# A change to a kernel

A Trainium2 kernel in raw Bass. Each change is traced through the code before it is run; then its result is given, and at the end why.

## The inputs

The reference program's inputs, by name, type and shape:

~~~text
x: float32 [64, 256, 256]
ctx_768: float32 [64, 120, 192]
L0_xattn_Wq: float32 [256, 256]
L0_xattn_Wk: float32 [192, 256]
L0_xattn_Wv: float32 [192, 256]
L0_xattn_Wo: float32 [256, 256]
L0_xattn_bo: float32 [256]
L0_ffn_ln1_g: float32 [256]
L0_ffn_ln1_b: float32 [256]
L0_ffn_w1: float32 [1024, 256]
L0_ffn_b1: float32 [1024]
L0_ffn_ln2_g: float32 [1024]
L0_ffn_ln2_b: float32 [1024]
L0_ffn_w2: float32 [256, 1024]
L0_ffn_b2: float32 [256]
~~~

## The kernel

This version passes the check below. Parts that the changes do not touch are left out, as marked.

~~~python
from contextlib import ExitStack
import numpy as np
import concourse.bass as bass
from concourse import mybir
P = 128
ALU = mybir.AluOpType
ACT = mybir.ActivationFunctionType
AX = mybir.AxisListType
F32 = mybir.dt.float32
F16 = mybir.dt.float16
BF16 = mybir.dt.bfloat16
HEADS = 8
LN_EPS = 1e-5
QMAX = 127.0
CLIP = 1e-5
# ... lines 16 to 19 left out
def live(b, n):
    return not isinstance(b, int) or 0 <= b < n
def after(eng, sem, count):
    if not (isinstance(count, int) and count <= 0):
        eng.wait_ge(sem, count)
def steps(eng, first, last, skew_first, skew_last, body, unroll=2, aside={}):
    skew_last -= (skew_last - skew_first) % unroll
    for i in range(first, skew_first):
        body(i, i % unroll)
        if i in aside:
            aside[i]()
    with eng.Fori(skew_first, skew_last - unroll + 1, unroll) as i:
        for n in range(unroll):
            body(i + n, n)
    for i in range(skew_last, last):
        body(i, i % unroll)
        if i in aside:
            aside[i]()
def xattn_ffn(nc, x, x_t, ctx_t_in, wq, wk, wv, wo, bo, ln1_g, ln1_b, w1, b1, ln2_g, ln2_b, w2, b2, out):
    NB, ROWS, D = x.shape
    KV = ctx_t_in.shape[3]
    F = w1.shape[2]
    T = ROWS // P
    C = D // P
    FC = F // P
    HD = D // HEADS
    HC = HEADS // C
# ... lines 47 to 52 stand in the diff
            return scope.enter_context(nc.sbuf_tensor(name, shape, dt))
        def sem(name):
            return ctx.enter_context(nc.semaphore(name))
        banks = ctx.enter_context(nc.psum_tensor("banks", [P, 8, 512], F32))
        bank = [banks[:, n, :] for n in range(4)]
# ... lines 58 to 60 left out
        ident_b = sb("ident_b", [P, P], BF16)
# ... lines 62 to 64 left out
        spread = sb("spread", [P, C * T, HC, 32], F16)
        part_sel = sb("part_sel", [P, C * T * HC])
        part_sign = sb("part_sign", [P, 1])
        head_map = sb("head_map", [P, T * C, HC])
        head_row = sb("head_row", [P, T * C])
        head_sel = sb("head_sel", [P, T * C, KV], F16)
        wq_c = sb("wq_c", [P, C, D])
        wo_sb = sb("wo_sb", [P, C, D])
        w_kv = sb("w_kv", [P, 3, D])
        bo_bc = sb("bo_bc", [P, D])
        neg_half = sb("neg_half", [P, 2 * T])
# ... lines 76 to 82 stand in the diff
        eps_t = sb("eps_t", [P, T])
        inv_d3 = sb("inv_d3", [P, T])
        inv_f3 = sb("inv_f3", [P, 1])
        hq = sb("hq", [P, NB, T, D], BF16)
        h_dq = sb("h_dq", [P, NB, T])
        bias_row = sb("bias_row", [P, NB, T, NBIAS], BF16)
        wq_load = sem("wq_load")
        s_load = sem("s_load")
        kv_load = sem("kv_load")
        s_sel = sem("s_sel")
# ... lines 93 to 99 stand in the diff
        s_head = sem("s_head")
        wq_sum = sem("wq_sum")
# ... lines 102 to 108 left out
        s_b1 = sem("s_b1")
# ... lines 110 to 112 left out
        xr_loaded = [sem(f"xr_loaded{r}") for r in range(4)]
# ... lines 114 to 139 left out
        xr_done = sem("xr_done")
        x1_done = sem("x1_done")
# ... lines 142 to 145 left out
        h_centred = sem("h_centred")
# ... lines 147 to 176 left out
        xr = sb("xr", [P, 4, T, D])
# ... lines 178 to 185 left out
        w2_sum = sb("w2_sum", [P, D], BF16)
        neg_one = sb("neg_one", [P, P], F16)
# ... lines 188 to 192 left out
        g_r = sb("g_r", [P, 2, T])
        g_max = sb("g_max", [P, 2, T])
        g_cl = sb("g_cl", [P, 2, T])
        g_qs = sb("g_qs", [P, 2, T])
        g_dq = sb("g_dq", [P, 4, T])
        h_inv = sb("h_inv", [P, NB, T])
# ... lines 199 to 204 stand in the diff
        scale_done = sem("scale_done")
        scale_inv = sem("scale_inv")
        split_chain = sem("split_chain")
        ht_ps = sem("ht_ps")
        ht_done = sem("ht_done")
        u_ps = sem("u_ps")
        gelu_done = sem("gelu_done")
# ... lines 212 to 214 left out
        gr_done = sem("gr_done")
        g_centred = sem("g_centred")
        g_affine = sem("g_affine")
        g_maxed = sem("g_maxed")
        g_clipped = sem("g_clipped")
        gqs_done = sem("gqs_done")
        gdq_done = sem("gdq_done")
        gq_done = sem("gq_done")
        gt_ps = sem("gt_ps")
        gt_done = sem("gt_done")
        y2_ps = sem("y2_ps")
        out_done = sem("out_done")
        stored = [sem(f"stored{r}") for r in range(4)]
# ... lines 228 to 232 left out
        ctx_t = sb("ctx_t", [P, 2, 2, KV], scope=early_mem)
        w1_raw = sb("w1_raw", [P, C, F], scope=early_mem)
        w2_raw = sb("w2_raw", [P, FC, D], scope=early_mem)
        b1_row = sb("b1_row", [1, F], scope=early_mem)
        b1_part = sb("b1_part", [1, 3, F], BF16, scope=early_mem)
        wq_sb = sb("wq_sb", [P, C, D], scope=early_mem)
        w_abs = sb("w_abs", [P, 2, 2], scope=early_mem)
        w_inv = sb("w_inv", [P, 2], scope=early_mem)
        early_mem.close()
        ffn_mem = ctx.enter_context(ExitStack())
# ... lines 243 to 249 stand in the diff
        probs = sb("probs", [KV, 2, HC, C, ROWS], scope=late_mem)
        q_t = sb("q_t", [P, 2, C, ROWS], scope=late_mem)
        k_t = sb("k_t", [P, 2, C, KV], scope=late_mem)
        v_sb = sb("v_sb", [KV, 4, D], scope=late_mem)
        o_raw = sb("o_raw", [P, 2, C, ROWS], scope=late_mem)
        late_mem.close()
        res = sb("res", [P, 4, T, D], scope=ffn_mem)
        g_t = sb("g_t", [P, T, FC, P], F16, scope=ffn_mem)
        late_pad = sb("late_pad", [P, 1024], scope=ffn_mem)
        g_dev = sb("g_dev", [P, T, F], BF16, scope=ffn_mem)
        gn_half = gn[:, :, :, :].bitcast(F16)
        gt_p = banks[:, 0:T, :].bitcast(F16).rearrange("p t (f n) -> p t f n", n=P)
        gt_words = banks[:, 0:T, :]
# ... lines 263 to 273 stand in the diff
            return min(b, NB) if isinstance(b, int) else b
        with nc.Block() as block:
# ... lines 276 to 295 stand in the diff
                def load_gains():
                    sp.wait_ge(x_ssq, NB * T)
# ... lines 298 to 304 stand in the diff
                    sp.dma_start(r_rows[b].rearrange("(p t) -> p t", t=T), x_r[:, q, :]).then_inc(r_stored[q], 16)
                def attn(i, n):
                    p, q = n % 2, 1 - n % 2
                    b = i + 3
                    if live(b, NB):
                        after(sp, q_done, b - 1)
                        sp.dma_start(ctx_t[:, q, :, :], ctx_t_in[b]).then_inc(ctx_loaded[q], 16)
                        after(sp, h_centred, b - 5)
                        sp.dma_start(xt[:, q, :, :], x_t[b]).then_inc(xt_loaded[q], 16)
                    b = i + 5
                    if live(b, NB):
                        after(sp, x_ssq, (b - 1) * T)
                        sp.dma_start(x_in[:, q, :, :], x[b].rearrange("(t p) n -> p t n", p=P)).then_inc(x_loaded[q], 16)
                    b = i + 3
                    if isinstance(i, int) and i == -3:
                        store_r(0, 0)
# ... lines 321 to 344 stand in the diff
                    pool.memset(m[:, :], 0.0).then_inc(s_id, 1)
                    pool.wait_ge(s_id, 2 * n + 1)
                    pool.affine_select(out=m[:, :], in_=m[:, :], compare_op=ALU.not_equal, fill=1.0,
# ... lines 348 to 353 stand in the diff
                pool.wait_ge(s_map, 3)
                pool.affine_select(out=head_map[:, :, :], in_=head_map[:, :, :], compare_op=ALU.not_equal, fill=1.0,
                                   base=0, pattern=[[-1, T * C], [-32, HC]], channel_multiplier=1).then_inc(s_map, 1)
                pool.affine_select(out=part_sel[:, :], in_=part_sel[:, :], compare_op=ALU.not_equal, fill=-1.0,
                                   base=-1, pattern=[[-SR, C * T * HC]], channel_multiplier=1).then_inc(s_map, 1)
                for n in range(2):
                    pool.wait_ge(s_map, 5 + n)
                    pool.affine_select(out=spread[:, :, :, :], in_=spread[:, :, :, :], compare_op=ALU.not_equal,
                                       fill=SUM_SCALE, base=-n, pattern=[[-SR, C * T], [-32, HC], [0, 32]],
                                       channel_multiplier=1).then_inc(s_map, 1)
                pool.wait_ge(s_const, N_CONST)
                def bias_here():
                    pool.wait_ge(s_load, 16 * 2)
                def round_weight(m):
# ... lines 368 to 373 stand in the diff
                    k = 5 * m
                    pool.wait_ge(scale_inv, m + 1)
                    pool.tensor_copy(bias_row[:, v, :, 0:3], h_inv[:, v, :].unsqueeze(3).to_broadcast([P, n, T, 3])).then_inc(split_chain, 1)
                    pool.wait_ge(split_chain, k + 1)
                    pool.tensor_tensor(h_res[:, v, :], h_inv[:, v, :], bias_row[:, v, :, 0], ALU.subtract).then_inc(split_chain, 1)
                    pool.wait_ge(split_chain, k + 2)
                    pool.tensor_copy(bias_row[:, v, :, 3:5], h_res[:, v, :].unsqueeze(3).to_broadcast([P, n, T, 2])).then_inc(split_chain, 1)
                    pool.wait_ge(split_chain, k + 3)
# ... lines 382 to 389 stand in the diff
                    pool.tensor_copy(h_dq[:, b, :], h_cl[:, q, :])
                    for t in range(T):
                        last = pool.tensor_scalar(h[:, r, t, :], h[:, r, t, :], h_qs[:, q, t:t + 1], MAGIC,
                                                  ALU.mult, ALU.add)
                    last.then_inc(hq_done, 1)
                def attn(i, n):
                    p, q = n % 2, 1 - n % 2
                    b = i + 3
                    if live(b, NB):
                        pool.wait_ge(x_ssq, b * T + T)
                        pool.tensor_tensor(x_var[:, q, :], x_dev[:, q, :], inv_d3[:, :], ALU.mult).then_inc(r_chain, 1)
                        pool.wait_ge(r_chain, b * 2 + 1)
                        pool.tensor_tensor(x_ve[:, q, :], x_var[:, q, :], eps_t[:, :], ALU.add).then_inc(r_chain, 1)
# ... lines 403 to 413 stand in the diff
                        pool.wait_ge(f_ve_done, b + 1)
                        pool.tensor_tensor(f_r[:, p, :], f_ve[:, p, :], neg_half[:, 0:T], ALU.pow).then_inc(f_r_done, 1)
# ... lines 416 to 418 left out
                def ffn(j, n):
                    p, q = n % 2, 1 - n % 2
                    r3 = (n + 3) % 4
                    b = j - 1
                    if live(b, NB):
                        pool.wait_ge(gqs_done, b + 1)
                        if live(j, NB):
                            pool.wait_ge(g_affine, j * T + T)
                        after(pool, out_done, (b - 3) * T)
                        pool.tensor_tensor(g_dq[:, r3, :], g_cl[:, q, :], w_mean[:, 1:2].to_broadcast([P, T]),
                                           ALU.mult).then_inc(gdq_done, 1)
                        for t in range(T):
                            pool.tensor_scalar(gn[:, q, t, :], gn[:, q, t, :], g_qs[:, q, t:t + 1], MAGIC_H,
                                               ALU.mult, ALU.add).then_inc(gq_done, 1)
                    b = j + 1
                    if live(b, NB):
                        pool.wait_ge(ssq_done, b * T + T)
                        pool.tensor_tensor(g_var[:, q, :], g_ssq[:, q, :], inv_f3[:, 0:1].to_broadcast([P, T]),
                                           ALU.mult).then_inc(gr_chain, 1)
                        pool.wait_ge(gr_chain, b * 2 + 1)
                        pool.tensor_tensor(g_ve[:, q, :], g_var[:, q, :], eps_t[:, :], ALU.add).then_inc(gr_chain, 1)
                        after(pool, g_affine, j * T)
                        pool.wait_ge(gr_chain, b * 2 + 2)
                        pool.tensor_tensor(g_r[:, q, :], g_ve[:, q, :], neg_half[:, 0:T], ALU.pow).then_inc(gr_done, 1)
                    b, r = j - 3, (n + 1) % 4
                    if live(b, NB):
# ... lines 445 to 468 stand in the diff
            @block.vector
            def _(dve):
                dve.memset(ones[:, :], 1.0).then_inc(s_const, 1)
                dve.memset(neg_one[:, :], -HALF_ONE).then_inc(s_const, 1)
# ... lines 473 to 475 left out
                for c in range(C * T):
                    dve.memset(sum_sel[:, c, SR * c:SR * (c + 1)], SUM_SCALE).then_inc(s_const, 1)
                dve.wait_ge(wq_sum, 1)
                dve.wait_ge(wq_load, 16)
                for c in range(C):
                    dve.scalar_tensor_tensor(out=wq_c[:, c, :], in0=bank[1][:, 0:D], scalar=-1.0 / D, in1=wq_sb[:, c, :],
                                             op0=ALU.mult, op1=ALU.add).then_inc(wq_centred, 1)
                dve.wait_ge(s_map, 5)
                dve.tensor_reduce(head_row[:, :], head_map[:, :, :], AX.X, ALU.add).then_inc(s_head, 1)
                dve.tensor_reduce(part_sign[:, :], part_sel[:, :], AX.X, ALU.add).then_inc(s_head, 1)
# ... lines 486 to 495 stand in the diff
                def mean_magnitude():
                    dve.wait_ge(mag_sum, 1)
                    dve.tensor_scalar(w_mean[:, :], bank[2][:, 0:2], 1.0 / (F * D), CLIP, ALU.mult, ALU.max).then_inc(mean_done, 1)
                    dve.wait_ge(mean_done, 1)
                    dve.reciprocal(w_inv[:, :], w_mean[:, :]).then_inc(mean_done, 1)
                def clamp_weight(n):
                    m, part = n // 2, n % 2
                    raw = (w1_raw, w2_raw)[m][:, :, :].rearrange("p a n -> p (a n)")[:, part * C * F // 2:(part + 1) * C * F // 2]
                    dve.wait_ge(w_rounded, m + 1)
                    dve.tensor_scalar(raw, raw, MAGIC - 1.0, MAGIC + 1.0, ALU.max, ALU.min).then_inc(w_clamped, 1)
                def split_bias(n):
                    if n % 2 == 0:
                        after(dve, s_b1, n)
                        dve.wait_ge(b1_load, 16)
                        dve.tensor_copy(b1_part[:, n // 2, :], b1_row[:, :]).then_inc(s_b1, 1)
                    else:
                        dve.wait_ge(s_b1, n)
                        dst = b1_row[:, :] if n == 1 else b1_part[:, 2, :]
# ... lines 514 to 520 left out
                aside = {1: rows_here, W_STEP + 12: mean_magnitude,
# ... lines 522 to 525 left out
                def attn(i, n):
                    p, q = n % 2, 1 - n % 2
                    r1, r2 = (n + 1) % 4, (n + 2) % 4
# ... lines 529 to 556 left out
                    if live(b, NB):
# ... lines 558 to 561 left out
                        for t in range(T):
                            last = dve.scalar_tensor_tensor(out=h[:, r1, t, :], in0=h[:, r1, t, :],
# ... lines 564 to 585 left out
                    if live(b, NB):
                        dve.wait_ge(h_affine, b + 1)
                        dve.tensor_reduce(h_max[:, q, :], h[:, r1, :, :], AX.X, ALU.max,
                                          apply_absolute_value=True).then_inc(h_maxed, 1)
                    b = i - 2
                    if live(b, NB):
                        after(dve, hq_cast, b - 3)
                        for t in range(T):
                            last = dve.scalar_tensor_tensor(out=h[:, r2, t, :], in0=xr[:, r2, t, :],
# ... lines 595 to 603 left out
                    if live(b, NB):
# ... lines 605 to 609 left out
                        dve.reciprocal(h_qs[:, q, :], h_cl[:, q, :]).then_inc(h_scaled, 1)
                    b = i + 2
                    if live(b, NB):
# ... lines 613 to 615 left out
                        dve.tensor_tensor(q_t[:, p, :, :].rearrange("p m (t n) -> p m t n", t=T),
                                          q_p.rearrange("p m (t n) -> p m t n", t=T),
                                          r_bc[:, p, :].rearrange("p (n t) -> p t n", t=T).unsqueeze(1).to_broadcast([P, C, T, P]),
                                          ALU.mult).then_inc(q_done, 1)
                def centre(j, p):
                    dve.wait_ge(gnm_done, j + 1)
                    after(dve, gt_ps, (j - 1) * T)
                    for t in range(T):
                        dve.scalar_tensor_tensor(out=gn[:, p, t, :], in0=g[:, p, t, :], scalar=g_nm[:, p, t:t + 1],
# ... lines 625 to 660 stand in the diff
                    dve.tensor_tensor(xr[:, r, :, :], y_p, xr[:, r, :, :], ALU.add).then_inc(x1_done, 1)
                def invert(b, r):
# ... lines 663 to 665 left out
                    dve.reciprocal(inv_sum[:, p, :], sum_p).then_inc(inv_done, 1)
                def split(b, r):
# ... lines 668 to 670 left out
                    dve.scalar_tensor_tensor(out=inv_part[:, p, :], in0=inv_hi[:, p, :], scalar=part_sign[:, 0:1],
                                             in1=inv_sum[:, p, :], op0=ALU.mult, op1=ALU.add).then_inc(split_done, 1)
# ... lines 673 to 691 left out
                def centre_h(b, r):
                    p = r % 2
                    dve.wait_ge(hq_cast, b - 3)
                    for t in range(T):
                        last = dve.scalar_tensor_tensor(out=h[:, r, t, :], in0=xr[:, r, t, :],
# ... lines 697 to 699 left out
                def affine_h(b, r):
# ... lines 701 to 703 left out
                    for t in range(T):
                        last = dve.scalar_tensor_tensor(out=h[:, r, t, :], in0=h[:, r, t, :],
# ... lines 706 to 709 left out
                    dve.tensor_reduce(h_max[:, p, :], h[:, r, :, :], AX.X, ALU.max,
                                      apply_absolute_value=True).then_inc(h_maxed, 1)
# ... lines 712 to 737 left out
                ffn(1, 1, True)
                statistics(NB - 1, 3)
                affine_h(NB - 2, 2)
                centre_h(NB - 1, 3)
                ffn(2, 2)
# ... lines 743 to 749 stand in the diff
                act.dma_start(w_kv[:, 0, :], wk[0:P, :]).then_inc(kv_load, 16)
                act.dma_start(w_kv[:, 1, :], wv[0:P, :]).then_inc(kv_load, 16)
                act.dma_start(w_kv[0:HALF, 2, :], wk[P:P + HALF, :]).then_inc(kv_load, 16)
                act.dma_start(w_kv[HALF:P, 2, :], wv[P:P + HALF, :]).then_inc(kv_load, 16)
                def place_weight(n):
                    m, part = n // 2, n % 2
                    raw, wt = ((w1_raw, w1_t), (w2_raw, w2_t))[m]
                    cols = slice(part * C * F // 2, (part + 1) * C * F // 2)
                    act.wait_ge(w_clamped, n + 1)
                    act.activation(wt[:, :, :].rearrange("p a n -> p (a n)")[:, cols],
                                   raw[:, :, :].rearrange("p a n -> p (a n)")[:, cols], ACT.Copy, bias=-MAGIC).then_inc(tern_done, 1)
                aside = {W_STEP + 15 + n: (lambda n=n: place_weight(n)) for n in range(4)}
                def cast_rows(b, r):
                    act.wait_ge(hq_done, b + 1)
                    act.activation(hq[:, b, :, :], h[:, r, :, :], ACT.Copy, bias=-MAGIC).then_inc(hq_cast, 1)
# ... lines 765 to 781 left out
                def attn(i, n):
# ... lines 783 to 808 left out
                    if live(b, NB):
# ... lines 810 to 813 left out
                        act.activation(v_sb[:, r, :], v_p, ACT.Copy).then_inc(v_done, 1)
                def deviation(b, t, p):
                    act.wait_ge(gelu_done, b * T + t + 1)
                    act.activation(g_dev[:, t, :], g[:, p, t, :], ACT.Square, scale=-float(F),
                                   bias=g_sum[:, p, t:t + 1], accum_out=g_ssq[:, p, t:t + 1]).then_inc(ssq_done, 1)
                def gelu(b, t, p):
                    act.wait_ge(u_ps, b * T + t + 1)
                    act.activation(g[:, p, t, :], u_p[t], ACT.Gelu, scale=h_dq[:, b, t:t + 1],
                                   accum_out=g_sum[:, p, t:t + 1]).then_inc(gelu_done, 1)
                def deviations(b, p):
                    after(act, gr_chain, (b - 1) * 2 + 1)
                    deviation(b, 0, p)
                    act.wait_ge(gelu_done, b * T + T)
                    act.activation(g_nm[:, p, :], g_sum[:, p, :], ACT.Copy, scale=-1.0 / F).then_inc(gnm_done, 1)
                    deviation(b, 1, p)
                def rows_turned(b, p):
# ... lines 830 to 848 stand in the diff
                        rows_turned(b, q)
                    b = j - 1
                    if live(b, NB):
                        gelus_turned(b)
                steps(act, A0, NB - 2, L0, L1, attn, 4, aside)
# ... lines 854 to 891 left out
            def _(pe):
# ... lines 893 to 908 left out
                def sum_magnitudes():
                    pe.wait_ge(mag_done, 4)
                    pe.wait_ge(q_done, W_STEP + 15)
                    pe.wait_ge(k_done, W_STEP + 15)
                    for n in range(2):
                        last = pe.matmul(bank[2][:, 0:2], ones[:, :], w_abs[:, n, :], start=(n == 0), stop=(n == 1))
                    last.then_inc(mag_sum, 1)
                    pe.wait_ge(mean_done, 1)
                def sum_weights():
                    pe.wait_ge(tern_done, 4)
                    pe.wait_ge(q_done, NB)
                    pe.wait_ge(k_done, NB)
                    for f in range(FC):
# ... lines 922 to 955 stand in the diff
                            pe.wait_ge(x1_done, NB)
                        for t in range(T):
                            pe.wait_ge(gq_done, b * T + t + 1)
                            after(pe, gt_done, (b - 1) * T + t + 1)
                            for f in range(FC):
                                last = pe.transpose(gt_p[:, t, f, :],
                                                    gn_half[:, q, t, 2 * f * P:2 * (f + 1) * P:2], ident_h[:, :])
                            last.then_inc(gt_ps, 1)
                        after(pe, out_done, b * T)
                        if isinstance(b, int) and b == 0:
                            pe.wait_ge(w2_summed, 1)
                        for t in range(T):
                            pe.wait_ge(gt_done, b * T + t + 1)
                            for f in range(FC):
                                pe.matmul(y2_p[:, t, :], g_t[:, t, f, :], w2_t[:, f, :],
                                          start=(f == 0), stop=False)
                            pe.matmul(y2_p[:, t, :], neg_one[:, :], w2_sum[:, :],
                                      start=False, stop=True).then_inc(y2_ps, 1)
                def maxima(b, p):
                    after(pe, probs_done, 4 * (b - 1))
                    pe.wait_ge(q_done, b + 1)
                    pe.wait_ge(k_done, b + 1)
                    for t in range(T):
                        for c in range(C):
                            for j in range(HC):
# ... lines 981 to 993 left out
                def sums(b, p):
                    after(pe, x1_done, b)
                    for c in range(C):
                        for t in range(T):
                            for j in range(HC):
                                last = pe.matmul(sum_p[strip(j), :], sum_sel[0:KV, c * T + t, :],
                                                 probs[:, p, j, c, t * P:(t + 1) * P],
                                                 start=(c == 0 and t == 0), stop=(c == C - 1 and t == T - 1),
                                                 skip_group_check=True)
# ... lines 1003 to 1016 left out
                def scores(b, p):
# ... lines 1018 to 1023 left out
                    for c in range(C):
                        for t in range(T):
                            for j in range(HC):
                                last = pe.matmul(sc_p[:, j, c, t * P:(t + 1) * P], head_sel[strip(j), t * C + c, :],
                                                 nm_t[strip(j), p, :], start=False, stop=(c == C - 1 and t == T - 1),
                                                 skip_group_check=True)
# ... lines 1030 to 1056 left out
                def attn(i, n):
# ... lines 1058 to 1073 left out
                    if live(i - 1, NB):
                        project(i - 1, q)
                steps(pe, A0, NB - 2, L0, L1, attn, 4, aside)
# ... lines 1077 to 1086 stand in the diff
                sum_weights()
                pe.wait_ge(probs_done, 4 * (NB - 1))
# ... lines 1089 to 1115 stand in the diff
       "L0_ffn_ln1_g", "L0_ffn_ln1_b", "w1_t", "L0_ffn_b1", "L0_ffn_ln2_g", "L0_ffn_ln2_b",
       "w2_t", "L0_ffn_b2"]
def laid_out(inputs):
# ... lines 1119 to 1124 left out
    for name, w in (("w1_t", a["L0_ffn_w1"]), ("w2_t", a["L0_ffn_w2"])):
        rows, cols = w.shape[1], w.shape[0]
# ... lines 1127 to 1142 left out
~~~

## The check

Each version is built for the chip and then run in the instruction-level simulator with its race detector on. The run must end, and the outputs must be finite and agree with the reference within bounds. A version can fail by a data race, a semaphore race, a deadlock, NaN or inf, wrong values, a read of memory that it has not written, or a refusal by the build. The simulator fills memory that was never written with NaN and refuses most reads of bytes that still belong to an earlier tile.

## Change 1, to the kernel above

~~~diff
--- before.py
+++ after.py
@@ -47,6 +47,7 @@
     HALF = P // 2
     SCALE = float(HD) ** -0.5
     NBIAS = 6
+    b1_rows = nc.dram_tensor("b1_rows", [NBIAS, F], BF16, kind="Internal").ap()
     r_rows = nc.dram_tensor("r_rows", [NB, ROWS], F32, kind="Internal").ap()
     with ExitStack() as ctx:
         def sb(name, shape, dt=F32, scope=ctx):
@@ -76,7 +77,7 @@
         w1_t = sb("w1_t", [P, C, F], BF16)
         w2_t = sb("w2_t", [P, FC, D], BF16)
         w_mean = sb("w_mean", [P, 2])
-        bias_mov = sb("bias_mov", [NBIAS, F], BF16)
+        bias_mov = sb("bias_mov", [P, 512], BF16)
         g1_bc = sb("g1_bc", [P, D])
         b1n_bc = sb("b1n_bc", [P, D])
         b2_bc = sb("b2_bc", [P, D])
@@ -93,7 +94,10 @@
         w_load = sem("w_load")
         b1_load = sem("b1_load")
         rows_load = sem("rows_load")
+        bias_stored = sem("bias_stored")
         bias_load = sem("bias_load")
+        b2_done = sem("b2_done")
+        strips_done = sem("strips_done")
         s_const = sem("s_const")
         s_id = sem("s_id")
         s_map = sem("s_map")
@@ -199,6 +203,7 @@
         h_res = sb("h_res", [P, NB, T])
         h_res2 = sb("h_res2", [P, NB, T])
         table = sb("table", [P, 1])
+        bias_strip = sb("bias_strip", [P, 2, T, F // 512, 32], BF16)
         gains_loaded = sem("gains_loaded")
         w2_summed = sem("w2_summed")
         w2s_ps = sem("w2s_ps")
@@ -243,7 +248,7 @@
         g2_bc = sb("g2_bc", [P, F], scope=ffn_mem)
         b2n_bc = sb("b2n_bc", [P, F], scope=ffn_mem)
         h_t = sb("h_t", [P, 2, T, C, P], BF16, scope=ffn_mem)
-        bias_st = sb("bias_st", [NBIAS, 2, T, P], BF16, scope=ffn_mem)
+        bias_st = sb("bias_st", [P, 2, P], BF16, scope=ffn_mem)
         g = sb("g", [P, 2, T, F], scope=ffn_mem)
         gn = sb("gn", [P, 2, T, F], scope=ffn_mem)
         late_mem = ExitStack()
@@ -263,11 +268,11 @@
         g_t_words = g_t[:, :, :, :].rearrange("p t f n -> p t (f n)").bitcast(F32)
         y2_p = bank[2].rearrange("p (t n) -> p t n", t=T)
         ht_p = bank[3][:, 0:C * P].bitcast(BF16).rearrange("p (t c n) -> p t c n", t=T, c=C)
-        biast_p = bank[3][0:NBIAS, 512 - 2 * P:512].rearrange("p (t n) -> p t n", t=T)
+        biast_p = bank[3][:, 512 - P:512]
         u_p = [pair_a.rearrange("p a n -> p (a n)"), pair_b.rearrange("p a n -> p (a n)")]
         A0, L0, L1 = -5, 24, NB - 5
         FFN_L0, FFN_L1, FFN_END = 4, NB - 3, NB + 3
-        N_CONST = 6 + C * T
+        N_CONST = 7 + C * T
         SPLIT = (0, (NB - 12) // 2, NB - 12, NB)
         W_STEP = 4
         def left(b):
@@ -276,20 +281,25 @@
             @block.sync
             def _(sp):
                 def load_rows():
-                    for dst, src in ((g1_bc, ln1_g), (b1n_bc, ln1_b)):
+                    for dst, src in ((g1_bc, ln1_g), (b1n_bc, ln1_b), (b2_bc, b2)):
                         sp.dma_start(dst[:, :], src.rearrange("(a n) -> a n", a=1).to_broadcast([P, D])).then_inc(rows_load, 16)
-                def load_late_rows():
+                def load_bias():
                     sp.dma_start(b1_row[:, :], b1.rearrange("(a n) -> a n", a=1)).then_inc(b1_load, 16)
-                    sp.dma_start(b2_bc[:, :], b2.rearrange("(a n) -> a n", a=1).to_broadcast([P, D])).then_inc(w_load, 16)
                 def load_weight(n):
                     part = slice(n % 4 * F * C // 4, (n % 4 + 1) * F * C // 4)
                     raw, src = ((w1_raw, w1), (w2_raw, w2))[n // 4]
                     sp.dma_start(raw[:, :, :].rearrange("p a n -> p (a n)")[:, part],
                                  src.rearrange("p a n -> p (a n)")[:, part]).then_inc(w_load, 16)
+                def store_bias():
+                    sp.wait_ge(s_b1, 4)
+                    for row, parts in ((0, 3), (3, 2), (5, 1)):
+                        sp.dma_start(b1_rows[row:row + parts].rearrange("(a r) n -> a (r n)", a=1),
+                                     b1_part[0:1, 0:parts, :].rearrange("a r n -> a (r n)")).then_inc(bias_stored, 16)
                 def place_bias():
-                    sp.wait_ge(s_b1, 4)
-                    for n, part in enumerate((0, 1, 2, 0, 1, 0)):
-                        sp.dma_start(bias_mov[n:n + 1, :], b1_part[0:1, part, :]).then_inc(bias_load, 16)
+                    sp.wait_ge(bias_stored, 16 * 3)
+                    for k in range(HC):
+                        m = k % 2
+                        sp.dma_start(bias_mov[32 * k:32 * k + NBIAS, :], b1_rows[:, m * 512:(m + 1) * 512]).then_inc(bias_load, 16)
                 def load_last():
                     sp.dma_start(wo_sb[:, :, :], wo.rearrange("(c p) n -> p c n", p=P)).then_inc(s_load, 16)
                     sp.dma_start(bo_bc[:, :], bo.rearrange("(a n) -> a n", a=1).to_broadcast([P, D])).then_inc(s_load, 16)
@@ -298,7 +308,7 @@
                     for dst, src in ((g2_bc, ln2_g), (b2n_bc, ln2_b)):
                         sp.wait_ge(kvq_ps, NB)
                         sp.dma_start(dst[:, :], src.rearrange("(a n) -> a n", a=1).to_broadcast([P, F])).then_inc(gains_loaded, 16)
-                aside = {-3: load_last, 0: load_rows, W_STEP - 1: load_late_rows, W_STEP + 9: place_bias, NB - 1: load_gains}
+                aside = {-3: load_last, 0: load_rows, W_STEP - 1: load_bias, W_STEP + 9: store_bias, W_STEP + 10: place_bias, NB - 1: load_gains}
                 aside.update({W_STEP + n: (lambda n=n: load_weight(n)) for n in range(8)})
                 def store_r(b, q):
                     sp.wait_ge(r_done, b + 1)
@@ -321,24 +331,22 @@
                         store_r(1, 1)
                     elif live(b, NB) and not (isinstance(i, int) and i == -2):
                         store_r(b, q)
-                    b, r = i + 1, (n + 1) % 4
-                    if live(b, NB):
-                        if not live(i + 3, NB):
-                            sp.wait_ge(h_centred, b - 3)
+                    b, r = i, n % 4
+                    if live(b, NB):
                         after(sp, x1_stored[r], (b - r) * 4)
                         sp.dma_start(xr[:, r, :, :], x[b].rearrange("(t p) n -> p t n", p=P)).then_inc(xr_loaded[r], 16)
-                    b, r = i - 2, (n + 2) % 4
-                    if live(b, NB):
-                        sp.wait_ge(x1_done, b + 1)
+                    b, r = i - 3, (n + 1) % 4
+                    if live(b, NB):
+                        sp.wait_ge(b2_done, b + 1)
                         sp.dma_start(out[b].rearrange("(t p) n -> p t n", p=P), xr[:, r, :, :]).then_inc(x1_stored[r], 16)
                     b = i + 3
                     if live(b, NB):
                         sp.wait_ge(r_stored[q], (b - q) * 8 + 16)
                         sp.dma_start(r_bc[:, q, :], r_rows[b].rearrange("(a n) -> a n", a=1).to_broadcast([P, ROWS])).then_inc(r_loaded[q], 16)
-                steps(sp, A0, NB + 2, L0, L1, attn, 4, aside)
+                steps(sp, A0, NB + 3, L0, L1, attn, 4, aside)
                 for r in range(4):
                     sp.wait_ge(x1_stored[r], NB * 4)
-                sp.wait_ge(bias_load, 16 * NBIAS)
+                sp.wait_ge(bias_load, 16 * HC)
             @block.gpsimd
             def _(pool):
                 for n, m in enumerate((ident_h, ident_b)):
@@ -348,6 +356,7 @@
                                        base=0, pattern=[[-1, P]], channel_multiplier=1).then_inc(s_id, 1)
                 for m, value in ((neg_half, -0.5), (eps_t, LN_EPS), (inv_d3, 1.0 / D ** 3), (inv_f3, 1.0 / F ** 3)):
                     pool.memset(m[:, :], value).then_inc(s_const, 1)
+                pool.memset(bias_strip[:, :, :, :, :], 0.0).then_inc(s_const, 1)
                 pool.memset(head_map[:, :, :], 0.0).then_inc(s_map, 1)
                 pool.memset(part_sel[:, :], 0.0).then_inc(s_map, 1)
                 pool.memset(spread[:, :, :, :], 0.0).then_inc(s_map, 1)
@@ -368,6 +377,10 @@
                     raw = (w1_raw, w2_raw)[m]
                     pool.wait_ge(mean_done, 2)
                     pool.tensor_scalar(raw[:, :, :], raw[:, :, :], w_inv[:, m:m + 1], MAGIC, ALU.mult, ALU.add).then_inc(w_rounded, 1)
+                def fill_strips(b, p):
+                    after(pool, ht_ps, b - 1)
+                    pool.tensor_copy(bias_strip[:, p, :, :, 0:NBIAS],
+                                     bias_row[:, b, :, :].unsqueeze(2).to_broadcast([P, T, F // 512, NBIAS])).then_inc(strips_done, 1)
                 def split_scales(m):
                     v = slice(SPLIT[m], SPLIT[m + 1])
                     n = SPLIT[m + 1] - SPLIT[m]
@@ -382,8 +395,21 @@
                     pool.tensor_tensor(h_res2[:, v, :], h_res[:, v, :], bias_row[:, v, :, 3], ALU.subtract).then_inc(split_chain, 1)
                     pool.wait_ge(split_chain, k + 4)
                     pool.tensor_copy(bias_row[:, v, :, 5], h_res2[:, v, :]).then_inc(split_chain, 1)
-                aside = {-1: bias_here, NB - 6: lambda: split_scales(0), NB - 5: lambda: split_scales(1)}
+                def first_strips():
+                    split_scales(1)
+                    pool.wait_ge(split_chain, 10)
+                    fill_strips(0, 0)
+                    fill_strips(1, 1)
+                aside = {-1: bias_here, 1: lambda: pool.wait_ge(rows_load, 16 * 3), NB - 6: lambda: split_scales(0), NB - 5: first_strips}
                 aside.update({W_STEP + 13 + n: (lambda n=n: round_weight(n)) for n in range(2)})
+                def add_bo(b, r):
+                    pool.wait_ge(xr_loaded[r], (b - r) * 4 + 16)
+                    pool.tensor_tensor(xr[:, r, :, :], xr[:, r, :, :], bo_bc[:, :].unsqueeze(1).to_broadcast([P, T, D]),
+                                       ALU.add).then_inc(xr_done, 1)
+                def add_b2(b, r):
+                    pool.wait_ge(h_centred, b + 1)
+                    pool.tensor_tensor(xr[:, r, :, :], xr[:, r, :, :], b2_bc[:, :].unsqueeze(1).to_broadcast([P, T, D]),
+                                       ALU.add).then_inc(b2_done, 1)
                 def quantise(b, r):
                     q = r % 2
                     pool.wait_ge(h_scaled, b + 1)
@@ -403,11 +429,12 @@
                         pool.wait_ge(r_chain, b * 2 + 2)
                         after(pool, r_stored[q], (b - q) * 8)
                         pool.tensor_tensor(x_r[:, q, :], x_ve[:, q, :], neg_half[:, 0:T], ALU.pow).then_inc(r_done, 1)
-                    b, r = i, n % 4
-                    if live(b, NB):
-                        pool.wait_ge(xr_loaded[r], (b - r) * 4 + 16)
-                        pool.tensor_tensor(xr[:, r, :, :], xr[:, r, :, :], bo_bc[:, :].unsqueeze(1).to_broadcast([P, T, D]),
-                                           ALU.add).then_inc(xr_done, 1)
+                    b = i - 3
+                    if live(b, NB):
+                        add_b2(b, (n + 1) % 4)
+                    b = i - 1
+                    if live(b, NB):
+                        add_bo(b, (n + 3) % 4)
                     b = i - 2
                     if live(b, NB):
                         after(pool, h_affine, b - 1)
@@ -445,24 +472,33 @@
                         pool.wait_ge(out_done, b * T + T)
                         pool.dma_start(out[b].rearrange("(t p) n -> p t n", p=P), res[:, r, :, :],
                                        accum_op=ALU.add).then_inc(stored[r], 16)
+                    b = j + 4
+                    if live(b, NB):
+                        fill_strips(b, p)
                 def power(b, m):
                     pool.wait_ge(h_affine, b - 1)
                     pool.wait_ge(f_ve_done, b + 1)
                     pool.tensor_tensor(f_r[:, m % 2, :], f_ve[:, m % 2, :], neg_half[:, 0:T], ALU.pow).then_inc(f_r_done, 1)
                 steps(pool, A0, NB, L0, L1, attn, 4, aside)
+                add_bo(NB - 1, 3)
+                add_b2(NB - 3, 1)
+                fill_strips(2, 0)
                 ffn(-1, 3)
                 power(NB - 2, 2)
                 ffn(0, 0)
                 quantise(NB - 3, 1)
+                add_b2(NB - 2, 2)
                 ffn(1, 1)
                 power(NB - 1, 3)
                 quantise(NB - 2, 2)
+                add_b2(NB - 1, 3)
                 ffn(2, 2)
                 quantise(NB - 1, 3)
                 split_scales(2)
-                ffn(3, 3)
+                pool.wait_ge(split_chain, 15)
                 for r in range(4):
                     pool.wait_ge(x1_stored[r], NB * 4)
+                ffn(3, 3)
                 steps(pool, FFN_L0, FFN_END, FFN_L0, FFN_L1, ffn, 4)
                 for r in range(4):
                     pool.wait_ge(stored[r], NB * 4)
@@ -486,10 +522,10 @@
                 dve.wait_ge(s_head, 2)
                 dve.tensor_copy(head_sel[:, :, :], head_row[:, :].unsqueeze(2).to_broadcast([P, T * C, KV])).then_inc(s_head, 1)
                 def rows_here():
-                    dve.wait_ge(rows_load, 16 * 2)
+                    dve.wait_ge(rows_load, 16 * 3)
                 def magnitude(n):
                     m, part = n // 2, n % 2
-                    dve.wait_ge(w_load, 16 * 9)
+                    dve.wait_ge(w_load, 16 * 8)
                     w = (w1_raw, w2_raw)[m][:, :, :].rearrange("p a n -> p (a n)")
                     dve.tensor_reduce(w_abs[:, part, m:m + 1], w[:, part * C * F // 2:(part + 1) * C * F // 2], AX.X, ALU.add,
                                       apply_absolute_value=True).then_inc(mag_done, 1)
@@ -625,36 +661,21 @@
                                                  in1=g2_bc[:, :], op0=ALU.add, op1=ALU.mult).then_inc(g_centred, 1)
                 def ffn(j, n, centred=False):
                     p, q = n % 2, 1 - n % 2
-                    r2 = (n + 2) % 4
-                    def residual(b, t):
-                        dve.wait_ge(y2_ps, b * T + T)
-                        dve.wait_ge(gdq_done, b + 1)
-                        if t == 0:
-                            after(dve, stored[r2], (b - r2) * 4)
-                        dve.scalar_tensor_tensor(out=res[:, r2, t, :], in0=y2_p[:, t, :], scalar=g_dq[:, r2, t:t + 1],
-                                                 in1=b2_bc[:, :], op0=ALU.mult, op1=ALU.add).then_inc(out_done, 1)
-                    if live(j, NB) and not centred:
+                    if not centred:
                         centre(j, p)
-                    if live(j, NB):
-                        dve.wait_ge(gr_done, j + 1)
-                        for t in range(T):
-                            dve.wait_ge(g_centred, j * T + t + 1)
-                            dve.scalar_tensor_tensor(out=gn[:, p, t, :], in0=gn[:, p, t, :], scalar=g_r[:, p, t:t + 1],
-                                                     in1=b2n_bc[:, :], op0=ALU.mult, op1=ALU.add).then_inc(g_affine, 1)
-                        dve.wait_ge(g_affine, j * T + T)
-                        dve.tensor_reduce(g_max[:, p, :], gn[:, p, :, :], AX.X, ALU.max,
-                                          apply_absolute_value=True).then_inc(g_maxed, 1)
-                    if live(j - 2, NB):
-                        residual(j - 2, 0)
-                    if live(j, NB):
-                        dve.wait_ge(g_maxed, j + 1)
-                        dve.tensor_scalar(g_cl[:, p, :], g_max[:, p, :], CLIP, 1.0 / QMAX, ALU.max, ALU.mult).then_inc(g_clipped, 1)
-                    if live(j - 2, NB):
-                        residual(j - 2, 1)
-                    if live(j, NB):
-                        dve.wait_ge(g_clipped, j + 1)
-                        after(dve, gq_done, (j - 1) * T)
-                        dve.reciprocal(g_qs[:, p, :], g_cl[:, p, :]).then_inc(gqs_done, 1)
+                    dve.wait_ge(gr_done, j + 1)
+                    for t in range(T):
+                        dve.wait_ge(g_centred, j * T + t + 1)
+                        dve.scalar_tensor_tensor(out=gn[:, p, t, :], in0=gn[:, p, t, :], scalar=g_r[:, p, t:t + 1],
+                                                 in1=b2n_bc[:, :], op0=ALU.mult, op1=ALU.add).then_inc(g_affine, 1)
+                    dve.wait_ge(g_affine, j * T + T)
+                    dve.tensor_reduce(g_max[:, p, :], gn[:, p, :, :], AX.X, ALU.max,
+                                      apply_absolute_value=True).then_inc(g_maxed, 1)
+                    dve.wait_ge(g_maxed, j + 1)
+                    dve.tensor_scalar(g_cl[:, p, :], g_max[:, p, :], CLIP, 1.0 / QMAX, ALU.max, ALU.mult).then_inc(g_clipped, 1)
+                    dve.wait_ge(g_clipped, j + 1)
+                    after(dve, gq_done, (j - 1) * T)
+                    dve.reciprocal(g_qs[:, p, :], g_cl[:, p, :]).then_inc(gqs_done, 1)
                 def add_y(b, r):
                     dve.wait_ge(xr_done, b + 1)
                     dve.wait_ge(y_ps, b + 1)
@@ -743,7 +764,7 @@
                 affine_h(NB - 1, 3)
                 invert_scales(2)
                 ffn(3, 3)
-                steps(dve, FFN_L0, FFN_END, FFN_L0, FFN_L1, ffn, 4)
+                steps(dve, FFN_L0, NB, FFN_L0, FFN_L1, ffn, 4)
             @block.scalar
             def _(act):
                 act.dma_start(wq_sb[:, :, :], wq.rearrange("(c p) n -> p c n", p=P)).then_inc(wq_load, 16)
@@ -830,19 +851,29 @@
                     act.wait_ge(ht_ps, b + 1)
                     after(act, u_ps, (b - 1) * T)
                     act.activation(h_t[:, p, :, :, :], ht_p, ACT.Copy)
-                    act.activation(bias_st[:, p, :, :], biast_p, ACT.Copy).then_inc(ht_done, 1)
+                    act.activation(bias_st[:, p, :], biast_p, ACT.Copy).then_inc(ht_done, 1)
                 def gelus_turned(b):
                     for t in range(T):
                         act.wait_ge(gt_ps, b * T + t + 1)
                         after(act, y2_ps, (b - 1) * T + t + 1)
                         act.activation(g_t_words[:, t, :], gt_words[:, t, :], ACT.Copy).then_inc(gt_done, 1)
+                def residual(b, t, r):
+                    act.wait_ge(y2_ps, b * T + t + 1)
+                    act.wait_ge(gdq_done, b + 1)
+                    if t == 0:
+                        after(act, stored[r], (b - r) * 4)
+                    act.activation(res[:, r, t, :], y2_p[:, t, :], ACT.Copy, scale=g_dq[:, r, t:t + 1]).then_inc(out_done, 1)
                 def ffn(j, n):
                     q = 1 - n % 2
                     b = j + 1
                     if live(b, NB):
                         after(act, g_centred, j * T)
-                        for t in range(T):
+                    for t in range(T):
+                        if live(b, NB):
                             gelu(b, t, q)
+                        if live(j - 2, NB):
+                            residual(j - 2, t, (n + 2) % 4)
+                    if live(b, NB):
                         deviations(b, q)
                     b = j + 3
                     if live(b, NB):
@@ -922,34 +953,37 @@
                         last = pe.matmul(y2_p[:, 0, :], ident_b[:, :], w2_t[:, f, :], start=(f == 0), stop=(f == FC - 1))
                     last.then_inc(w2s_ps, 1)
                 aside = {-1: row_maps, 0: last_loads, W_STEP + 12: sum_magnitudes}
-                def rows_up(b, t, p):
+                def rows_up(b, p):
                     pe.wait_ge(ht_done, b + 1)
-                    after(pe, gelu_done, (b - 1) * T + t + 1)
-                    for m in range(F // 512):
-                        cols = slice(m * 512, (m + 1) * 512)
-                        for c in range(C):
-                            pe.matmul(u_p[t][:, cols], h_t[:, p, t, c, :], w1_t[:, c, cols],
-                                      start=(c == 0), stop=False)
-                        last = pe.matmul(u_p[t][:, cols], bias_st[:, p, t, :], bias_mov[:, cols],
-                                         start=False, stop=True)
-                    last.then_inc(u_ps, 1)
-                def turn_rows(b):
+                    for t in range(T):
+                        after(pe, gelu_done, (b - 1) * T + t + 1)
+                        for m in range(F // 512):
+                            cols = slice(m * 512, (m + 1) * 512)
+                            for c in range(C):
+                                pe.matmul(u_p[t][:, cols], h_t[:, p, t, c, :], w1_t[:, c, cols],
+                                          start=(c == 0), stop=False, skip_group_check=True)
+                    for t in range(T):
+                        for m in range(F // 512):
+                            k = 32 * (2 * t + m)
+                            last = pe.matmul(u_p[t][:, m * 512:(m + 1) * 512], bias_st[k:k + NBIAS, p, :],
+                                             bias_mov[k:k + NBIAS, :], start=False, stop=True, skip_group_check=True)
+                    last.then_inc(u_ps, T)
+                def turn_rows(b, p):
                     after(pe, ht_done, b)
                     for t in range(T):
                         for c in range(C):
                             pe.transpose(ht_p[:, t, c, :], hq[:, b, t, c * P:(c + 1) * P], ident_b[:, :])
-                        last = pe.matmul(biast_p[:, t, :], bias_row[:, b, t, :], ident_b[:, :],
-                                         start=True, stop=True)
-                    last.then_inc(ht_ps, 1)
+                    pe.wait_ge(strips_done, b + 1)
+                    pe.matmul(biast_p, bias_strip[:, p, :, :, :].rearrange("p t m n -> p (t m n)"), ident_b[:, :],
+                              start=True, stop=True).then_inc(ht_ps, 1)
                 def ffn(j, n):
                     p, q = n % 2, 1 - n % 2
                     b = j + 2
                     if live(b, NB):
-                        for t in range(T):
-                            rows_up(b, t, p)
+                        rows_up(b, p)
                     b = j + 3
                     if live(b, NB):
-                        turn_rows(b)
+                        turn_rows(b, q)
                     b = j - 1
                     if live(b, NB):
                         if isinstance(b, int) and b == 0:
@@ -1077,10 +1111,9 @@
                 maxima(NB - 1, 1)
                 values(NB - 3, 1)
                 sums(NB - 3, 1)
-                pe.wait_ge(split_chain, 10)
                 pe.wait_ge(v_done, NB)
                 pe.wait_ge(q_done, NB)
-                turn_rows(0)
+                turn_rows(0, 0)
                 turn_minima(NB - 1, 1)
                 scores(NB - 2, 0)
                 spread_inverses(NB - 3, 1)
@@ -1089,27 +1122,23 @@
                 scores(NB - 1, 1)
                 values(NB - 2, 2)
                 project(NB - 3, 1)
-                pe.wait_ge(bias_load, 16 * NBIAS)
+                pe.wait_ge(bias_load, 16 * HC)
                 pe.wait_ge(probs_done, 4 * NB)
-                rows_up(0, 0, 0)
+                rows_up(0, 0)
                 sums(NB - 2, 0)
-                rows_up(0, 1, 0)
-                turn_rows(1)
+                turn_rows(1, 1)
                 spread_inverses(NB - 2, 0)
                 project(NB - 2, 0)
                 values(NB - 1, 3)
-                rows_up(1, 0, 1)
                 sums(NB - 1, 1)
-                rows_up(1, 1, 1)
-                turn_rows(2)
+                rows_up(1, 1)
+                turn_rows(2, 0)
                 spread_inverses(NB - 1, 1)
                 project(NB - 1, 1)
-                for t in range(T):
-                    rows_up(2, t, 0)
-                turn_rows(3)
+                rows_up(2, 0)
+                turn_rows(3, 1)
                 ffn(1, 1)
                 ffn(2, 2)
-                pe.wait_ge(split_chain, 15)
                 ffn(3, 3)
                 steps(pe, FFN_L0, FFN_END, FFN_L0, FFN_L1, ffn, 4)
 INS = ["x", "x_t", "ctx_t", "L0_xattn_Wq", "L0_xattn_Wk", "L0_xattn_Wv", "L0_xattn_Wo", "L0_xattn_bo",
~~~

### Trace

1. The diff, hunk by hunk.
- New DRAM `b1_rows`. `bias_mov` goes from [6,F] to [P,512]. New semaphores are `bias_stored`, `b2_done` and `strips_done`. New buffer `bias_strip`.
- `bias_st` becomes [P,2,P]. `biast_p` becomes bank 3, columns 384..511. `N_CONST` rises by 1.
- SP: `b2` joins `rows_load` and leaves `w_load`. The bias goes through DRAM. xr loads move to b=i and stores to b=i-3 behind `b2_done`.
- Pool: strip memset, `fill_strips`, `add_bo` at i-1, `add_b2` at i-3, and a reordered tail.
- DVE: `residual` is removed, and the waits become 48 and 128.
- ACT: `residual` reads `y2_p` in bank 2 and writes `res`.
- PE: `rows_up` does both t, with bias matmuls on four row strips. `turn_rows` uses one strip matmul. The tail is reordered.

2. Shapes. `y2_p` splits 512 columns by T, and `C*P` and `D` fill the array code consistently with T=2, C=2, D=256, F=1024, HC=4. A strip index is k=2t+m, from 0 to 3. `bias_mov[32k:32k+6]` receives columns m=k%2 of the six rows. Transposing `bias_strip` puts (t,m,0..5) on partitions 32k..32k+5 of `bias_st`. Each bias matmul therefore meets its own half.

3. Does DRAM hold the right rows? `store_bias` writes rows 0..2 with parts 0,1,2, rows 3..4 with parts 0,1, and row 5 with part 0, the old order (0,1,2,0,1,0). It waits `s_b1` 4. `place_bias` waits `bias_stored` 48, the full total of three DMAs. PE waits `bias_load` 64, which is four DMAs. Closed.

4. Constants and loads. DVE's two memsets plus four for `sum_sel`, and Pool's four, made 10 = 6+4. The strip memset makes 11 = 7+4. `rows_load` now totals 48, and DVE and Pool wait 48. `w_load` totals 128 from eight weight pieces, and DVE waits 128. Pool's wait is at aside 1, before `add_b2(0)` at i=3.

5. xr slots. The removed `h_centred` wait guarded reloading a slot. Now load b waits `x1_stored[r]` at (b-r)*4. That store waits `b2_done`, and `add_b2` waits `h_centred` b+1. For b=4, r=0: 16 is reached by store 0 at SP step 3, behind Pool step 3, behind the centring of row 0. For the last row NB-1, SP runs to i=NB+2, so its store happens. `statistics` has left-out lines, but its DVE call stands before `centre_h` for the same row. Removed guard replaced.

6. Do the strips order correctly? Slot b%2 is refilled after `ht_ps` b-1, which counts `turn_rows(b-2)`. First trips: fill 0 and 1 after `split_chain` 10, then fill 2 after `ht_ps` 1. `ffn(-1)` fills 3 after `ht_ps` 2, and `ffn(0)` fills 4 after `ht_ps` 3. A middle trip j=8 fills 12 into slot 0 after `ht_ps` 11. The last fill is NB-1 at j=NB-5. Chain value 15 is waited before `ffn(3,3)`, whose fill is row 7. PE reads behind `strips_done` b+1. Ordered.

7. Could the tail deadlock? Pool's fill 3 waits for `turn_rows(1)`. That needs `sums(NB-2)`, hence x1 of NB-3, which needs no later Pool work. Fill 4 waits for `turn_rows(2)`, whose strip is fill 2. `turn_rows(4)` in PE's `ffn(1)` needs fill 4, already issued in Pool's `ffn(0)`. ACT's and DVE's tail order is partly left out, but nothing printed closes a cycle.

8. `rows_up`. One `then_inc(u_ps, T)` gives 2 per row, so gelu waits of 2b+1 and 2b+2 both pass after every matmul of the row. The four bias matmuls use different row tiles, and each targets its own half of `u_p[t]`. Those are four banks, so the row-tile rule of the PSUM page is not broken. For b=0, `probs_done` 4*NB comes first.

9. ACT's `residual`. `res` slot waits are (b-r)*4, 16 per store. For b=4, r=0: 16. `g_dq` slot b%4 is written before `gdq_done` b+1 and reused after `out_done` (b-3)*T. Copy with a [P,1] scale is an ordinary ACT operand form. ACT may read PSUM and write fp32 SBUF. Counts agree.

10. Bank 2 under the new `residual`. The removed DVE code had `dve.wait_ge(y2_ps, b * T + T)` for either t. The new line is `act.wait_ge(y2_ps, b * T + t + 1)`. `y2_p = bank[2].rearrange("p (t n) -> p t n", t=T)` puts t=0 in columns 0..255 and t=1 in columns 256..511 of the same bank. Question: does anything order PE's t=1 matmuls before ACT's read of t=0?

11. Run b=0. PE's t=0 group ends with `y2_ps` = 1. PE then waits `gt_done` 2 and writes `y2_p[:, 1, :]` with eight matmuls plus the `neg_one` one, and only then is `y2_ps` 2. ACT gave `gt_done` 2 in `gelus_turned(0)`, before `ffn(2)`. In `ffn(2)` it runs `gelu(3, 0)`, which waits `u_ps` 7. That count comes from `rows_up(3)` in PE's `ffn(1)`, issued before y2 of row 0, so it orders nothing. `residual(0, 0)` then needs `y2_ps` 1, `gdq_done` 1 and nothing of t=1. A middle trip j=10, b=8 is the same: wait 17, while t=1 ends at 18.

12. The last trip, j=NB+1, b=NB-1: `b = j + 1` is not live, so no gelu stands before the read. ACT finished `gelus_turned(NB-1)` and goes straight to `y2_ps` = (NB-1)*2+1. At that moment PE starts nine matmuls into the other half of bank 2, while ACT reads 256 columns. The Trainium skill's PSUM page states that a TensorE write and a ScalarE read of one bank and quadrant collide even at disjoint columns, and must be guarded by bank. `gdq_done` comes from Pool well before and does not close it. This one stays open.

13. Weighing. Slots, counts, strips and the DRAM bounce close on printed lines. Bank 2 is read by ACT for t=0 with no order against PE's t=1 writes on every row, and the final rows overlap almost by construction. The forecast is a PSUM bank conflict between `residual(b, 0)` and the t=1 y2 matmuls, met first at row 0 or soon after. The remaining doubt is whether the detector works by bank or by bytes.

Verdict before the run: it fails with a data race (chance of passing: 20 in 100).

### Result

The version failed with a data race.

~~~text
PsumBankConflict: PSUM bank conflict (core 0): Activation READ(banks) and the earlier PE WRITE(banks) both use PSUM bank 2, partitions 0-31, and nothing orders them: the earlier instruction is PE instruction #5431 and engine Activation is only synchronized with PE instructions through #5422.
Prior Instruction I-9071 :  PE Matmult out=[dt.float32@banks_set+1280:[[4096, 128], [1, 256]]] in=[dt.bfloat16@w2_sum_set:[[256, 128], [1, 256]], dt.float16@neg_one_set:[[128, 128], [1, 128]]] start_tensor_calc=False stop_tensor_calc=True tile_size=(128, 128) tile_position=(0, 0)  update:S[y2_ps]++1
Current Instruction I-4888 : ACT Activation wait:S[gdq_done]>=1 out=[dt.float32@res_set:[[2048, 128], [1, 256]]] in=[dt.float32@banks_set+1024:[[4096, 128], [1, 256]], 0, dt.float32@g_dq_set:[[8, 128], [1, 1]], 0] func=ActivationFunctionType.Copy  update:S[out_done]++1
~~~

## Trying a fix

Steps 10 and 11 found it. PE #5431, writing `banks+1280` and raising `y2_ps`, closes row 0's t=1 group; the ACT read at `banks+1024` with `gdq_done` 1 is `residual(0, 0)`. #5422, nine earlier, is likely t=0's close. The read must await both groups.

~~~diff
--- before.py
+++ after.py
@@ -859,5 +859,5 @@
                         act.activation(g_t_words[:, t, :], gt_words[:, t, :], ACT.Copy).then_inc(gt_done, 1)
                 def residual(b, t, r):
-                    act.wait_ge(y2_ps, b * T + t + 1)
+                    act.wait_ge(y2_ps, b * T + T)
                     act.wait_ge(gdq_done, b + 1)
                     if t == 0:
~~~

Both reads now follow every PE write of the row to bank 2, and the next row's writes already wait `out_done`. A deadlock is unlikely: `gelus_turned(b)` gives both `gt_done` counts one ACT `ffn` step before `residual(b, 0)`, and PE's t=1 group needs nothing later. The remaining risk is a fault in later rows or in values, hidden because the run stopped at row 0. Chance of passing: 80 in 100.

The patched version passed the check.

The pass confirms that waiting for both of a row's `y2_ps` increments ends the conflict; the patched version was not run on a chip. The patch cures it: `residual` follows the t=1 matmuls as well. It gives up letting the t=0 read start during those matmuls, an overlap within one bank. The change's other hunks passed together, and no run tested one alone.

## Why change 1 failed

The rule is on the Trainium skill's PSUM page: a TensorE write and a ScalarE read in one bank and quadrant must be ordered, even at disjoint columns. Before the change, DVE's `dve.wait_ge(y2_ps, b * T + T)` protected both halves of `y2_p`.

A chip would be harmed when the accesses overlap: the PSUM page measures `PSUM_COLLISION` for TensorE write against ScalarE read, mostly with wrong data for the reader. This kernel on a chip is not run.

The trace in hindsight. Steps 10 and 11 decided it. Recounted: the waits 7 for `gelu(3, 0)` and 17 against 18 for b=8 hold. The result settles step 13's doubt, since the checker objected by bank although the columns are disjoint. It also confirms row 0 as the first meeting. The failing run stopped before the last-row overlap of step 12. Step 7 rested partly on left-out ACT and DVE tail lines, and step 5 touched left-out `statistics` lines; the patched version's pass showed no deadlock and no fault in the `xr` slots.

To carry over. When the reader of a PSUM bank shared by two accumulation groups moves to another engine or gets a finer wait, check that every TensorE write to the same bank and quadrants is ordered before or after the read, not just the writes to the columns read.
